# A change to a kernel

A Trainium2 kernel in raw Bass. Each change is traced through the code before it is run; then its result is given, and at the end why.

## The inputs

From the reference program:

~~~python
kernel_name = 'mk_adaln_ffn_d1_seqx_r2_54912a'
_drawn_inputs = setup_inputs
def setup_inputs(seed: int=0):
    np.random.seed(seed)
    _w = jnp.asarray
    def _rec_inputs():
        import jax
        import jax.numpy as jnp
        _rk = jax.random.key(seed)
        x = -7.109e-05 + 0.9999 * jax.random.normal(jax.random.fold_in(_rk, 1), (8, 512, 512), jnp.float32)
        _lenS = 512 - jax.random.randint(jax.random.fold_in(_rk, 7), (8,), 0, max(1, 512 // 4) + 1, jnp.int32)
        _lenS2 = 512 - jax.random.randint(jax.random.fold_in(_rk, 8), (8,), 0, max(1, 512 // 4) + 1, jnp.int32)
        cond_512 = 0.0061147 + 1.02565 * jax.random.normal(jax.random.fold_in(_rk, 11), (8, 256), jnp.float32)
        return (x, cond_512)
    x, cond_512 = _rec_inputs()
    def _L0_cond_setup():
        import jax, jax.numpy as jnp
        import numpy as np
        W_DIM = 256
        CLAMP = 256.0
        key = jax.random.key(seed)
        ks = jax.random.split(key, 6)
        B, L, C = (8, 4096, 512)
        return {'x': jax.random.normal(ks[0], (B, L, C), dtype=jnp.float32), 'w': jax.random.normal(ks[1], (B, W_DIM), dtype=jnp.float32), 'weight': jax.random.normal(ks[2], (C, C), dtype=jnp.float32), 'bias': jax.random.normal(ks[3], (C,), dtype=jnp.float32), 'affine_w': jax.random.normal(ks[4], (C, W_DIM), dtype=jnp.float32), 'affine_b': jnp.ones((C,), dtype=jnp.float32)}
    _L0_cond_all = _L0_cond_setup()
    _L0_cond_in = {k: v for k, v in _L0_cond_all.items() if k in ('weight', 'bias', 'affine_w', 'affine_b')}
    del _L0_cond_all
    def _L0_ffn_setup():
        import jax, jax.numpy as jnp
        import numpy as np
        from math import ceil
        CAPACITY_FACTOR = 2.0
        MIN_CAPACITY = 4
        key = jax.random.key(seed)
        ks = jax.random.split(key, 4)
        B, S, D, Di, E = (4, 1024, 512, 2048, 8)
        x = jax.random.normal(ks[0], (B, S, D), dtype=jnp.float32)
        Wr = jax.random.normal(ks[1], (D, E), dtype=jnp.float32) * D ** (-0.5)
        W1 = jax.random.normal(ks[2], (E, D, Di), dtype=jnp.float32) * D ** (-0.5)
        b1 = jnp.zeros((E, Di), dtype=jnp.float32)
        W2 = jax.random.normal(ks[3], (E, Di, D), dtype=jnp.float32) * Di ** (-0.5)
        b2 = jnp.zeros((E, D), dtype=jnp.float32)
        return {'x': x, 'Wr': Wr, 'W1': W1, 'b1': b1, 'W2': W2, 'b2': b2}
    _L0_ffn_all = _L0_ffn_setup()
    _L0_ffn_in = {k: v for k, v in _L0_ffn_all.items() if k in ('Wr', 'W1', 'b1', 'W2', 'b2')}
    del _L0_ffn_all
    return {'x': x, 'cond_512': cond_512, 'L0_cond_weight': _L0_cond_in['weight'], 'L0_cond_bias': _L0_cond_in['bias'], 'L0_cond_affine_w': _L0_cond_in['affine_w'], 'L0_cond_affine_b': _L0_cond_in['affine_b'], 'L0_ffn_Wr': _L0_ffn_in['Wr'], 'L0_ffn_W1': _L0_ffn_in['W1'], 'L0_ffn_b1': _L0_ffn_in['b1'], 'L0_ffn_W2': _L0_ffn_in['W2'], 'L0_ffn_b2': _L0_ffn_in['b2']}
def setup_inputs(seed=0):
    import zlib
    import numpy as np
    out = dict(_drawn_inputs(seed))
    spreads = {'L0_cond_affine_b': (1.0, 0.2), 'L0_ffn_b1': (0.0, 0.272), 'L0_ffn_b2': (0.0, 0.1)}
    factors = {}
    for name, (base, spread) in spreads.items():
        noise = np.random.default_rng([zlib.crc32(name.encode()), seed]).standard_normal(out[name].shape)
        drawn = base * np.exp(spread * noise) if base else spread * noise
        out[name] = jnp.asarray(drawn.astype(out[name].dtype))
    for name, factor in factors.items():
        out[name] = (out[name] * factor).astype(out[name].dtype)
    return out
~~~

## The kernel

This version passes the check below. Parts that the changes do not touch are left out, as marked.

~~~python
import concourse.bass as bass
from concourse import mybir
from contextlib import ExitStack
def adaln_moe_kernel(nc, xT, x, condT, WT, biasT, affWT, affbT, WrT, W1, b1T, W2, b2, out):
    f32 = mybir.dt.float32
    f32r = mybir.dt.float32r
    bf16 = mybir.dt.bfloat16
    i32 = mybir.dt.int32
    u32 = mybir.dt.uint32
    u16 = mybir.dt.uint16
    ALU = mybir.AluOpType
    ACT = mybir.ActivationFunctionType
# ... lines 13 to 15 left out
    E = 8
    K = 1024
    NJ = 16
    NBLK = 2 * NJ
    NX = E - 1
# ... lines 21 to 23 left out
    with ctx:
        def sb(name, shape, dt):
            return ctx.enter_context(nc.sbuf_tensor(name, shape, dt))
# ... lines 27 to 48 left out
        W1S = at("W1S", 96, [128, 3, 2, 512], f32r)
        W2S = at("W2S", 72, [128, 3, 2, 512], f32r)
        W1R = at("W1R", 84, [128, 3, 512], f32)
        W2R = at("W2R", 90, [128, 3, 512], f32)
        HS = at("HS", 148, [128, 3, 2, 512], f32r)
        HF = at("HF", 160, [128, 2, 512], f32)
        OB = at("OB", 164, [128, 4, 512], f32)
        BG0 = at("BG0", 132, [128, 4, 512], f32)
        XC = at("XC", 0, [128, 2, 2, 4, 512], f32r)
        YH = at("YH", 32, [128, 4, 512], f32r)
        YL = at("YL", 40, [128, 4, 512], f32r)
        WSQ = at("WSQ", 48, [128, 4, 512], f32)
        WHL = at("WHL", 56, [128, 2, 4, 512], f32r)
        YT = [at("YT0", 128, [128, 4, 512], f32), at("YT1", 136, [128, 4, 512], f32)]
        WTraw = at("WTraw", 144, [128, 4, 512], f32)[:, :, :]
        AWT = at("AWT", 152, [128, 2, 512], f32)[:, :, :]
        XB = [at(f"XB{i}", 156 + 8 * i, [128, 4, 512], f32)[:, :, :] for i in range(2)]
        B2 = sb("B2", [128, 2, 512], f32)
        RH = sb("RH", [128, 5, NT, 8], bf16)
        V = sb("V", [128, 5, NT, 8], bf16)
        HM = sb("HM", [128, NT, 8], bf16)
        S = sb("S", [128, NT, E], f32)
        S2 = sb("S2", [128, 256], f32)
        slo = sb("slo", [128, NT, E], i32)
        shi = sb("shi", [128, NT, E], i32)
        ident = sb("ident", [128, 128], f32)
        io128 = sb("io128", [128, 128], f32)
        BO = sb("BO", [128, 128], bf16)
        TRI = sb("TRI", [128, 128], bf16)
        b1 = sb("b1", [128, E * NJ], f32)
        idx = sb("idx", [128, E, 8], u32)
        G = sb("G", [128, E, 8], f32)
        cand = sb("cand", [128, 4], i32)
        cnext = sb("cnext", [128, 4, 4], i32)
        cnt = sb("cnt", [128, 3], bf16)
        r1 = sb("r1", [128, 4], bf16)
        affb = sb("affb", [128, 4], f32)
# ... lines 86 to 97 stand in the diff
        gtab = sb("gtab", [128, 2], f32)
        mx = sb("mx", [128, 4], f32)
        lg = sb("lg", [128, 4, E], f32)
        ex = sb("ex", [128, 4, E], f32)
        sm = sb("sm", [128, 4], f32)
        rs = sb("rs", [128, 4], f32)
        SC = OB[:, :, :].rearrange("p c n -> p (c n)")
        sg, se, mg, me, junk = (SC[:, 256 * i:256 * i + 256] for i in range(5))
        SQ = SC[:, 0:1024]
        S2h = SC[:, 1280:1408].bitcast(bf16)
        sa = YL[:, 2, 0:256]
        sbq = YL[:, 3, 0:256]
        sr = WSQ[:, 2, 0:256]
        sr2 = WSQ[:, 2, 256:512]
        XW = XF[:, :, :].rearrange("p a n -> p (a n)")
        taken = [0]
        def early(dims, dt):
            n = 1
            for d in dims:
                n *= d
            words = (n + 1) // 2 if dt == bf16 else n
            v = XW[:, taken[0]:taken[0] + words]
            taken[0] += words
            v = v if dt == f32 else v.bitcast(dt)
            v = v[:, 0:n]
            if len(dims) == 2:
                v = v.rearrange("p (a b) -> p a b", a=dims[0])
            return v
        sty2 = early([4, NB], f32)
        dv = early([4, NB], f32)
        dsq = early([4, NB], f32)
        dr = early([4, NB], f32)
        de = early([4, NB], f32)
        Jm = early([128], i32)
        slo0 = early([NT], i32)
        shi0 = early([NT], i32)
        J8 = early([8], i32)
        TT = early([11, 8], i32)
        C0 = early([8], i32)
        CN = early([8, 8], i32)
        ge0 = early([7, NT], bf16)
        cnt0 = early([7], bf16)
        mge = early([2, NT], bf16)
        sc0 = early([2 * NT], f32)
        sw0 = early([2, NT], f32)
        sl0 = early([NT], i32)
        nsl0 = sb("nsl0", [128, NT], f32)
# ... lines 145 to 152 stand in the diff
        Pt = ctx.enter_context(nc.psum_tensor("Pt", [128, 4, 512], f32))
        BB = [BBt[:, i, :] for i in range(4)]
        TB, IB = Pt[:, 0, :], Pt[:, 1, :]
        AB = [Pt[:, 2, :], Pt[:, 3, :]]
        def list_bank(e):
            return IB if e < 2 else (Pt, BBt)[1][:, PD, :]
        YP = [WSQ[:, :, :].rearrange("p c n -> p (c n)").bitcast(u16).rearrange("p (t k n) -> p t k n", t=4, k=8),
              XU[:, :, :, :]]
        def planes(b, h, c):
            return YP[b % 2][:, :, 4 * h + c, :]
        def words(b, c):
            return YT[b % 2][:, c, :].bitcast(u16).rearrange("p (t n h) -> p t n h", t=4, h=2)
        def wt(hl, c):
            return WHL[:, hl, c, :]
        def halves(n):
            return XF[:, n % 2, :].bitcast(u16).rearrange("p (n h) -> p n h", h=2)
        def x_block(t):
            return 6 + 2 * t
        def asf(ap):
            return ap.bitcast(f32)
        PROD = {1: (1, 1), 2: (2, 2), 3: (6, 0), 4: (0, 6), 5: (3, 4), 6: (4, 5), 7: (5, 3)}
        def wslot(g):
            return RG[:, g % 2, :].rearrange("p (l w n) -> p l w n", l=2, w=7)
        def w2slot(j):
            return RG[:, j % 2, 0:1024].rearrange("p (l n) -> p l n", l=2)
        def hslot(j):
            return RG[:, j % 2, 1024:3072].rearrange("p (l n) -> p l n", l=2)
        XFB = XF[:, :, :].rearrange("p a (b n) -> p (a b) n", b=2)
        P1C, U3 = PU[:, 0, :], PU[:, 1, :]
        def U2(g):
            return PU[:, 2 + g % 2, :]
        def hcol(t):
            return 512 + 128 * t if t < 4 else 128 * (t - 4)
        def raw_released(eng, u):
            n, k = u // 16, u % 16
            if k < 8:
                eng.wait_ge(s_wlr, 8 * n + k + 1)
# ... lines 190 to 196 left out
        s_cst = sem("s_cst")
# ... lines 198 to 222 left out
        s_l1 = sem("s_l1")
# ... lines 224 to 246 left out
        s_p = sem("s_p")
# ... lines 248 to 298 left out
        def _(eng):
# ... lines 300 to 331 left out
            def load_b2(e):
                eng.dma_start(B2[:, e % 2, :], b2[e:e + 1, :].broadcast_to([128, 512])).then_inc(s_b2[e % 2], 16)
# ... lines 334 to 378 left out
                load_w2(i)
                if i < 7:
                    transposes(i + 1)
                if i == 25:
                    for r in range(8, 12):
                        transposes(r)
                if i in (28, 30):
                    transposes(12 + i - 28)
                    transposes(13 + i - 28)
            for u in range(3):
                load_raw(u)
            for n in range(NX):
                for k in range(16):
                    u = 16 * n + k
                    if u >= 3:
                        load_raw(u)
                    if k == 4 and n + 1 < NX:
                        eng.wait_ge(s_bg, 4 + 8 * n)
                        load_b2(n + 2)
                    if n + 1 < NX and k >= 13:
                        for q in ((0, 1, 2, 3), (4, 5), (6, 7))[k - 13]:
                            transposes(16 + 8 * n + q)
            for i in range(4):
                eng.wait_ge(s_yd[i], 16 * 8)
            eng.wait_ge(s_sc, 16 * (8 + 8 * NX))
        @block.gpsimd
        def _(eng):
            eng.memset(ident[:, :], 0.0).then_inc(s_p, 1)
            eng.wait_ge(s_p, 1)
            eng.affine_select(out=ident[:, :], in_=ident[:, :], compare_op=ALU.not_equal, fill=1.0,
                              base=0, pattern=[[-1, 128]], channel_multiplier=1).then_inc(s_id, 1)
            eng.memset(gtab[:, :], 0.0).then_inc(s_cst, 1)
            eng.iota(io128[:, :], pattern=[[1, 128]], base=0, channel_multiplier=0,
                     allow_small_or_imprecise_dtypes=True).then_inc(s_cst, 1)
            eng.iota(Jt[:, :], pattern=[[1, 128]], base=128, channel_multiplier=-1).then_inc(s_cst, 1)
            eng.iota(V[:, 0, :, :], pattern=[[0, 256]], base=0, channel_multiplier=1,
                     allow_small_or_imprecise_dtypes=True).then_inc(s_cst, 1)
# ... lines 416 to 449 stand in the diff
            eng.tensor_tensor(RH[:, :, :, :], V[:, :, :, 0:1].broadcast_to([128, 5, NT, 8]),
                              HM[:, None, :, :].broadcast_to([128, 5, NT, 8]), ALU.mult).then_inc(s_R, 1)
            def gather(r, e, c):
                if r >= 4:
                    eng.wait_ge(s_xt[r % 4], 16 * (r // 4))
                eng.indirect_dma_start(
                    XR[:, r % 4, :], None, y_d[:, :],
                    bass.IndirectOffsetOnAxis(idx[:, e, c:c + 1], 0),
                    bounds_check=NT * 128 - 1, oob_is_err=True).then_inc(s_gat[r % 4], 16)
            def gather_pairs(n):
                eng.wait_ge(s_idx, n + 2)
                if n:
                    eng.wait_ge(s_hlo, 16 * n - 14)
                for m in range(4):
                    gather(8 + 8 * n + 2 * m, n + 1, 4 + m)
                    gather(9 + 8 * n + 2 * m, n + 1, m)
            def scatter(k, e, c, src):
                eng.wait_ge(s_ob, k + 1)
                eng.indirect_dma_start(
                    out[:, :], bass.IndirectOffsetOnAxis(idx[:, e, c:c + 1], 0),
                    src, None,
                    bounds_check=NT * 128 - 1, oob_is_err=True,
                    compute_op=ALU.add).then_inc(s_sc, 16)
            for i in range(4):
                eng.wait_ge(s_yd[i], 16 * 8)
            eng.wait_ge(s_idx, 1)
            for c in range(8):
                gather(c, 0, c)
            for i in range(4):
                eng.wait_ge(s_xt[i], 32)
            for q in range(4):
                eng.wait_ge(s_A, 8 + 2 * q)
                eng.dma_start(out[1024 * q:1024 * q + 1024, :], x[1024 * q:1024 * q + 1024, :]).then_inc(s_o0, 16)
            eng.wait_ge(s_o0, 64)
            for t in range(4):
                scatter(t, 0, t, OB[:, t, :])
            gather_pairs(0)
            eng.wait_ge(s_sc, 64)
            for t in range(4):
                scatter(4 + t, 0, 4 + t, OB[:, t, :])
            for n in range(NX):
                if n + 1 < NX:
                    gather_pairs(n + 1)
                eng.wait_ge(s_sc, 16 * (8 + 8 * n))
                for t in range(8):
                    scatter(8 + 8 * n + t, n + 1, t, OBx[:, t, :])
        @block.scalar
        def _(eng):
            def xm_hi(b, cs):
                eng.wait_ge(s_x[b % 2], 16 * ((b + 1) // 2))
                if b >= 2:
                    eng.wait_ge(s_cp, 4 * (b - 1))
                for c in cs:
                    eng.activation(XC[:, b % 2, 0, c, :], XB[b % 2][:, c, :], ACT.Copy,
                                   scale=sty[:, c, b:b + 1]).then_inc(s_xmh, 1)
            def evac(b, o):
                eng.wait_ge(s_cp, 4 * b + o + 1)
                if b >= 2:
                    eng.wait_ge(s_yl, 4 * (b - 1))
                eng.activation(YT[b % 2][:, o, :], BB[o][:, :], ACT.Identity,
                               scale=dco[:, o, b:b + 1], bias=biasc[:, o:o + 1]).then_inc(s_ce, 1)
            def y_hi(b, c):
                if b and c == 0:
                    eng.wait_ge(s_rp, b)
                eng.wait_ge(s_cl, 4 * b + c + 1)
                eng.activation(YH[:, c, :], YT[b % 2][:, c, :], ACT.Copy).then_inc(s_yh, 1)
            def upper(b, c):
                if b >= 2 and c == 0:
                    for t in range(4):
                        eng.wait_ge(s_rt[t], 16 * (b - 1))
                eng.wait_ge(s_cl, 4 * b + c + 1)
                eng.activation(planes(b, 0, c), words(b, c)[:, :, :, 1], ACT.Copy).then_inc(s_pu, 1)
            def l1(b):
# ... lines 523 to 529 stand in the diff
            for c in range(4):
                eng.wait_ge(s_wt[c], 16)
                eng.activation(wt(0, c), WTraw[:, c, :], ACT.Copy).then_inc(s_wth, 1)
                eng.wait_ge(s_sty, c + 1)
                eng.wait_ge(s_x0[c], 16)
                eng.activation(XC[:, 0, 0, c, :], XB[0][:, c, :], ACT.Copy,
                               scale=sty[:, c, 0:1]).then_inc(s_xmh, 1)
            eng.activation(WSQ[:, :, :], WTraw[:, :, :], ACT.Square).then_inc(s_wsq, 1)
            xm_hi(1, (0, 1, 2, 3))
            eng.wait_ge(s_c["small"], 16)
            eng.activation(RW[:, :, 0:E], wr[:, :, :], ACT.Copy).then_inc(s_wr, 1)
            eng.wait_ge(s_id, 1)
            eng.activation(IR[:, :], ident[:, :], ACT.Copy).then_inc(s_idr, 1)
            eng.wait_ge(s_dvv, 1)
            eng.activation(dsq[:, :, :], dv[:, :, :], ACT.Sqrt).then_inc(s_dsq, 1)
            eng.wait_ge(s_dco, 1)
            eng.wait_ge(s_c["bias"], 16)
            for b in range(NB):
                evac(b, 0)
                if b:
                    upper(b - 1, 2)
                    upper(b - 1, 3)
                evac(b, 1)
                if b:
                    l1(b - 1)
                if 0 < b < NB - 1:
                    xm_hi(b + 1, (0, 1))
                evac(b, 2)
                if b == 0:
                    evac(b, 3)
                for c in range(3):
                    y_hi(b, c)
                if 0 < b < NB - 1:
                    xm_hi(b + 1, (2, 3))
                if b:
                    exps(b - 1)
                    evac(b, 3)
                y_hi(b, 3)
# ... lines 568 to 573 left out
            def w1_hi(i):
# ... lines 575 to 577 left out
                eng.activation(W1S[:, i % 3, 0, :], W1R[:, i % 3, :], ACT.Copy).then_inc(s_w1h, 1)
            def w2_hi(i):
# ... lines 580 to 584 left out
                eng.activation(W2S[:, i % 3, 0, :], W2R[:, i % 3, :], ACT.Copy).then_inc(s_w2h, 1)
            def x_upper(r):
# ... lines 587 to 594 left out
                eng.activation(halves(r)[:, :, 1], XU[:, r % 4, 0:4, :].rearrange("p c n -> p (c n)"),
                               ACT.Copy).then_inc(s_it, 1)
            def x_hi(n):
# ... lines 598 to 600 left out
                eng.activation(XT0[n // 4][:, 0, :, 128 * t:128 * t + 128],
                               XF[:, n % 2, :].rearrange("p (c n) -> p c n", c=4), ACT.Copy).then_inc(s_xh, 1)
            def xp_hi(M):
# ... lines 604 to 613 left out
                eng.activation(XT[:, 0:3, 0, :, q], XFB[:, 1:4, :].rearrange("p b (k n) -> p b k n", k=2),
                               ACT.Copy).then_inc(s_xhr, 1)
                eng.wait_ge(s_T, M + 1)
                eng.activation(XT[:, 3:7, 0, :, q], TT4[:, :, :].rearrange("p b (k n) -> p b k n", k=2),
                               ACT.Copy).then_inc(s_xht, 1)
            def hi_raw(g):
# ... lines 620 to 631 left out
                eng.activation(wslot(g)[:, 0, 0:3, :], RAW[:, u % 3, 1:4, :], ACT.Copy).then_inc(s_whr, 1)
            def hi_S(g):
# ... lines 634 to 636 left out
                eng.activation(wslot(g)[:, 0, 3:7, :], ST[:, :, :], ACT.Copy).then_inc(s_whs, 1)
            def copy_p1(g):
# ... lines 639 to 641 left out
                eng.activation(P1C, (Pt, BBt)[g % 2][:, PA, :], ACT.Copy).then_inc(s_cp1, 1)
# ... lines 643 to 657 left out
            def chunk_hi(jj):
# ... lines 659 to 667 left out
                eng.activation(w2slot(j)[:, 0, :], RAW[:, u % 3, :, :].rearrange("p b n -> p (b n)")
                               [:, 512 * (j % 2):512 * (j % 2) + 512], ACT.Copy).then_inc(s_v2h, 1)
                eng.wait_ge(s_gdb, 8 * n + j // 2 + 1)
                eng.wait_ge(s_gca, 8 * n + j // 2 + 1)
                eng.activation(hslot(j)[:, 0, :], H[:, j, :], ACT.Copy).then_inc(s_hh, 1)
            def gated_bias(n, t):
# ... lines 674 to 677 left out
                eng.activation(BGx[:, t, :], B2[:, e % 2, :], ACT.Copy, scale=G[:, e, t:t + 1]).then_inc(s_bg, 1)
            eng.wait_ge(s_cst, 5)
# ... lines 680 to 719 left out
            for t in range(4):
                eng.activation(BG0[:, t, :], B2[:, 0, :], ACT.Copy, scale=G[:, 0, 4 + t:5 + t]).then_inc(s_bg, 1)
# ... lines 722 to 745 left out
                        for t in range(4):
                            gated_bias(n, 4 * (j - 14) + t)
                if n + 1 < NX:
                    hi_raw(8 * n + 8)
                    hi_S(8 * n + 8)
        @block.vector
        def _(eng):
            chain = [0]
            def link(ins):
                chain[0] += 1
                ins.then_inc(s_v, 1)
                eng.wait_ge(s_v, chain[0])
            eng.wait_ge(s_c["aff"], 48)
            def style(c):
                eng.wait_ge(s_sp, c + 1)
                eng.scalar_tensor_tensor(sty[:, c, :], (TB, IB, *AB)[c][:, 0:8], 1.0 / 16.0,
                                         affb[:, c:c + 1].broadcast_to([128, NB]), ALU.mult, ALU.add).then_inc(s_sty, 1)
            def xm_lo_chunk(b, c):
                eng.wait_ge(s_xmh, 4 * b + c + 1)
                eng.scalar_tensor_tensor(XC[:, b % 2, 1, c, :], XB[b % 2][:, c, :], sty[:, c, b:b + 1],
                                         asf(XC[:, b % 2, 0, c, :]), ALU.mult, ALU.subtract).then_inc(s_xml, 1)
            for c in range(4):
                eng.wait_ge(s_wt[c], 16)
                eng.wait_ge(s_wth, c + 1)
                if c == 0:
                    style(0)
                eng.tensor_tensor(wt(1, c), WTraw[:, c, :], asf(wt(0, c)), ALU.subtract).then_inc(s_wtl, 1)
                if c == 0:
                    for k in range(1, 4):
                        style(k)
                    eng.wait_ge(s_sty, 4)
                eng.wait_ge(s_x0[c], 16)
                xm_lo_chunk(0, c)
                if c == 0:
                    eng.tensor_tensor(sty2[:, :, :], sty[:, :, :], sty[:, :, :], ALU.mult).then_inc(s_sty, 1)
            def xm_lo(b, cs):
                eng.wait_ge(s_x[b % 2], 16 * ((b + 1) // 2))
# ... lines 783 to 789 stand in the diff
            link(eng.tensor_scalar(BOS[:, :], BO[:, :], 2.0 ** 64, None, ALU.mult))
            eng.tensor_scalar(DT[:, :], Jt[:, :], 128.0, -1.0, ALU.is_lt, ALU.mult)
            eng.memset(TT[:, 10, :], 0)
            eng.memset(sw0[:, :, :], 0.0)
            for m in range(10):
                last = eng.tensor_scalar(TT[:, m, :], J8[:, :], 27 - 3 * m, None, ALU.logical_shift_left)
            link(last)
            eng.wait_ge(s_wr, 1)
            eng.tensor_tensor(RW[:, :, E:2 * E], wr[:, :, :], asf(RW[:, :, 0:E]),
                              ALU.subtract).then_inc(s_wr, 1)
            eng.wait_ge(s_dp, 16)
            eng.tensor_scalar(dv[:, :, :], TB[:, 0:32].rearrange("p (c b) -> p c b", c=4), 1e-8, None,
                              ALU.add).then_inc(s_dvv, 1)
            eng.wait_ge(s_dsq, 1)
            link(eng.reciprocal(dr[:, :, :], dsq[:, :, :]))
            link(eng.tensor_tensor(de[:, :, :], dv[:, :, :], dr[:, :, :], ALU.mult))
            link(eng.tensor_tensor(de[:, :, :], de[:, :, :], dr[:, :, :], ALU.mult))
            link(eng.tensor_scalar(de[:, :, :], de[:, :, :], -0.5, 1.5, ALU.mult, ALU.add))
            eng.tensor_tensor(dco[:, :, :], dr[:, :, :], de[:, :, :], ALU.mult).then_inc(s_dco, 1)
            def clip(b, o):
                eng.wait_ge(s_ce, 4 * b + o + 1)
                yv = YT[b % 2][:, o, :]
                eng.tensor_scalar(yv, yv, -CLAMP, CLAMP, ALU.max, ALU.min).then_inc(s_cl, 1)
            def y_lo(b, c):
                eng.wait_ge(s_yh, 4 * b + c + 1)
                eng.tensor_tensor(YL[:, c, :], YT[b % 2][:, c, :], asf(YH[:, c, :]),
                                  ALU.subtract).then_inc(s_yl, 1)
            def lower(b, c):
                if b >= 2 and c == 0:
                    for t in range(4):
                        eng.wait_ge(s_rt[t], 16 * (b - 1))
                eng.wait_ge(s_cl, 4 * b + c + 1)
                eng.tensor_copy(planes(b, 1, c), words(b, c)[:, :, :, 0]).then_inc(s_pl, 1)
            def softmax(q):
                eng.wait_ge(s_lt, q + 1)
                lt = AB[q % 2][:, 0:4 * E].rearrange("p (t e) -> p t e", t=4)
                link(eng.tensor_reduce(mx[:, :], lt, AX.X, ALU.max))
                if q:
                    eng.wait_ge(s_ex, q)
                eng.tensor_tensor(lg[:, :, :], lt, mx[:, :, None].broadcast_to([128, 4, E]),
# ... lines 830 to 833 left out
                eng.tensor_tensor(S[:, 4 * q:4 * q + 4, :], ex[:, :, :],
                                  rs[:, :, None].broadcast_to([128, 4, E]), ALU.mult).then_inc(s_S, 1)
# ... lines 836 to 863 left out
            for m in range(10):
                link(eng.tensor_tensor(ge0[:, :, :], S0[:, None, :].broadcast_to([128, 7, NT]),
                                       C0f[:, 1:8, None].broadcast_to([128, 7, NT]), ALU.is_ge))
                with nc.allow_low_precision(reason="counts up to 32 are exact"):
                    eng.tensor_reduce(cnt0[:, :], ge0[:, :, :], AX.X, ALU.add).then_inc(s_cnt0, 1)
                eng.tensor_tensor(CN[:, :, :], C0[:, :, None].broadcast_to([128, 8, 8]),
                                  TT[:, m + 1:m + 2, :].broadcast_to([128, 8, 8]), ALU.bitwise_or).then_inc(s_v, 1)
# ... lines 871 to 873 left out
                link(eng.tensor_tensor(CNf[:, 1:8, :], (IB, AB[0])[m % 2][:, 0:7, None].broadcast_to([128, 7, 8]),
# ... lines 875 to 888 left out
            def prepare():
# ... lines 890 to 892 left out
                link(eng.tensor_copy(S2[:, :], TB[:, 0:256]))
                link(eng.tensor_copy(S2h.bitcast(u16), S2[:, :].bitcast(u16)[:, 1::2]))
            def count(n):
                step = 1 << (28 - 2 * n)
                fine = step < 1 << 16
                for k in range(1, 4):
                    dst = (junk, sg, se)[k - 1]
                    last = eng.tensor_scalar(dst if fine else dst[:, 0:128].bitcast(bf16), S2[:, :] if fine else S2h, candf[:, k:k + 1], None, ALU.is_ge, ALU.add,
# ... lines 901 to 906 left out
            def select(n):
                eng.wait_ge(s_pc, n + 1)
                eng.wait_ge(s_v, chain[0])
                link(eng.tensor_tensor(cnextf[:, 1:4, :], (IB, TB)[n % 2][:, 0:3, None].broadcast_to([128, 3, 4]),
# ... lines 911 to 926 left out
            def offsets():
                eng.wait_ge(s_off, 1)
                for h in range(2):
                    q = slice(128 * h, 128 * h + 128)
                    eng.scalar_tensor_tensor(sa[:, q], sg[:, q], IB[:, h:h + 1], mg[:, q], ALU.add, ALU.mult)
                    eng.scalar_tensor_tensor(sbq[:, q], se[:, q], IB[:, 2 + h:3 + h], me[:, q],
                                             ALU.add, ALU.mult).then_inc(s_slot, 1)
            def slots():
                eng.wait_ge(s_slt, 1)
                bits = TB[:, 0:256].bitcast(i32)
# ... lines 937 to 950 left out
            def build_rhs(e):
# ... lines 952 to 954 left out
                eng.tensor_tensor(HM[:, :, :], hi.broadcast_to([128, NT, 8]),
                                  io128[:, None, 0:8].broadcast_to([128, NT, 8]), ALU.is_equal).then_inc(s_hm, 1)
# ... lines 957 to 959 left out
                eng.tensor_tensor(RH[:, :, :, :], V[:, :, :, e:e + 1].broadcast_to([128, 5, NT, 8]),
                                  HM[:, None, :, :].broadcast_to([128, 5, NT, 8]), ALU.mult).then_inc(s_R, 1)
            def build_oh(e, q):
# ... lines 963 to 966 left out
                eng.tensor_tensor((OH0 if e < 2 else OHx)[:, q, :, :],
                                  (slo[:, 8 * q:8 * q + 8, e:e + 1] if e else
                                   slo0[:, 8 * q:8 * q + 8, None]).broadcast_to([128, 8, 128]),
                                  io128[:, None, :].broadcast_to([128, 8, 128]), ALU.is_equal).then_inc(s_oh, 1)
# ... lines 971 to 980 left out
            def w1_lo(i):
                eng.wait_ge(s_w1h, i + 1)
                eng.tensor_tensor(W1S[:, i % 3, 1, :], W1R[:, i % 3, :], asf(W1S[:, i % 3, 0, :]),
                                  ALU.subtract).then_inc(s_w1l, 1)
            def w2_lo(i):
                eng.wait_ge(s_w2h, i + 1)
                eng.tensor_tensor(W2S[:, i % 3, 1, :], W2R[:, i % 3, :], asf(W2S[:, i % 3, 0, :]),
# ... lines 988 to 1000 left out
            def x_lo(n):
                eng.wait_ge(s_xh, n + 1)
                q = slice(128 * (n % 4), 128 * (n % 4) + 128)
                eng.tensor_tensor(XT0[n // 4][:, 1, :, q], XF[:, n % 2, :].rearrange("p (c n) -> p c n", c=4),
                                  asf(XT0[n // 4][:, 0, :, q]), ALU.subtract).then_inc(s_xl, 1)
            def xp_sums(M):
# ... lines 1007 to 1011 left out
                link(eng.tensor_tensor(TT4[:, 0:2, :], XFB[:, 0:1, :].broadcast_to([128, 2, 256]), XFB[:, 1:3, :],
# ... lines 1013 to 1015 left out
            def xp_lo(M):
                q = slice(128 * (M % 4), 128 * (M % 4) + 128)
                eng.wait_ge(s_xhr, M + 1)
                eng.tensor_tensor(XT[:, 0:3, 1, :, q], XFB[:, 1:4, :].rearrange("p b (k n) -> p b k n", k=2),
                                  asf(XT[:, 0:3, 0, :, q]), ALU.subtract).then_inc(s_xlr, 1)
                eng.wait_ge(s_xht, M + 1)
                eng.wait_ge(s_T, M + 1)
                eng.tensor_tensor(XT[:, 3:7, 1, :, q], TT4[:, :, :].rearrange("p b (k n) -> p b k n", k=2),
                                  asf(XT[:, 3:7, 0, :, q]), ALU.subtract).then_inc(s_xlt, 1)
# ... lines 1025 to 1039 left out
            def lo_raw(g):
                u = g + 8 * (g // 8)
                eng.wait_ge(s_whr, g + 1)
                eng.tensor_tensor(wslot(g)[:, 1, 0:3, :], RAW[:, u % 3, 1:4, :], asf(wslot(g)[:, 0, 0:3, :]),
                                  ALU.subtract).then_inc(s_wlr, 1)
            def lo_S(g):
                eng.wait_ge(s_whs, g + 1)
                eng.wait_ge(s_sS, g + 1)
                eng.tensor_tensor(wslot(g)[:, 1, 3:7, :], ST[:, :, :], asf(wslot(g)[:, 0, 3:7, :]),
# ... lines 1049 to 1058 left out
            def c22_c21(g):
                eng.wait_ge(s_P[4], g + 1)
                eng.wait_ge(s_u3, g + 1)
                eng.tensor_tensor(banks(g)[:, PB:PD + 1, :], banks(g)[:, PC:PD + 1:2, :],
                                  U3[:, None, :].broadcast_to([128, 2, 512]), ALU.add).then_inc(s_cc, 1)
# ... lines 1064 to 1067 left out
            def chunk_lo(jj):
# ... lines 1069 to 1071 left out
                eng.tensor_tensor(w2slot(j)[:, 1, :], RAW[:, u % 3, :, :].rearrange("p b n -> p (b n)")
                                  [:, 512 * (j % 2):512 * (j % 2) + 512], asf(w2slot(j)[:, 0, :]),
                                  ALU.subtract).then_inc(s_v2l, 1)
                eng.wait_ge(s_hh, jj + 1)
                eng.tensor_tensor(hslot(j)[:, 1, :], H[:, j, :], asf(hslot(j)[:, 0, :]),
# ... lines 1077 to 1116 left out
            for i in range(NBLK):
# ... lines 1118 to 1121 left out
                eng.tensor_tensor(HS[:, i % 3, 1, :], HF[:, i % 2, :], asf(HS[:, i % 3, 0, :]),
# ... lines 1123 to 1155 left out
            for n in range(NX):
                for k in range(8):
# ... lines 1158 to 1166 left out
                    if k == 5 and n + 2 < E:
# ... lines 1168 to 1173 left out
                    if n + 2 < E and 1 <= k <= 4:
# ... lines 1175 to 1179 left out
                for j in range(1, 16):
                    chunk_lo(16 * n + j)
                    if n + 3 < E and j == 3:
# ... lines 1183 to 1200 left out
        def _(eng):
            mm = nc.tensor.matmul
            eng.wait_ge(s_c["aff"], 48)
            for c in range(4):
                for k in range(2):
                    last = mm((TB, IB, *AB)[c][:, 0:8], AWT[:, k, 128 * c:128 * c + 128], cT[:, k, :],
# ... lines 1207 to 1209 left out
            for n in range(3):
                mm(BB[0][:, 0:128], ident[:, :], ident[:, :], start=True, stop=True)
            def demod(n):
                o, c = n // 4, n % 4
                if n == 0:
                    eng.wait_ge(s_wsq, 1)
                    eng.wait_ge(s_sty, 5)
                mm(TB[:, 8 * o:8 * o + 8], WSQ[:, c, 128 * o:128 * o + 128], sty2[:, c, :],
                   start=(c == 0), stop=(c == 3)).then_inc(s_dp, 1)
            def cond(b, o, cs):
                if b and cs[0] == 0:
                    eng.wait_ge(s_ce, 4 * (b - 1) + o + 1)
                for c in cs:
                    if o == 0:
                        eng.wait_ge(s_xmh, 4 * b + c + 1)
                        eng.wait_ge(s_xml, 4 * b + c + 1)
                    for n, (a, d) in enumerate(((0, 0), (0, 1), (1, 0))):
                        last = mm(BB[o][:, :], wt(a, c)[:, 128 * o:128 * o + 128], XC[:, b % 2, d, c, :],
                                  start=(c == 0 and n == 0), stop=(c == 3 and n == 2))
                if cs[-1] == 3:
                    last.then_inc(s_cp, 1)
            def cond0():
                for c in range(4):
                    eng.wait_ge(s_xmh, c + 1)
                    eng.wait_ge(s_wtl, c + 1)
                    eng.wait_ge(s_xml, c + 1)
                    for o in range(4):
                        for n, (a, d) in enumerate(((0, 0), (0, 1), (1, 0))):
                            last = mm(BB[o][:, :], wt(a, c)[:, 128 * o:128 * o + 128], XC[:, 0, d, c, :],
                                      start=(c == 0 and n == 0), stop=(c == 3 and n == 2))
                            k = 12 * (c - 2) + 3 * o + n
                            if 0 <= k < 16:
                                demod(k)
                        if c == 3:
                            last.then_inc(s_cp, 1)
            def router(b):
                if b == 0:
                    eng.wait_ge(s_wr, 2)
                    eng.wait_ge(s_dvv, 1)
                if b >= 2:
                    eng.wait_ge(s_l1, b - 1)
                for c in range(4):
# ... lines 1252 to 1263 stand in the diff
                for t in range(4):
                    last = mm(AB[b % 2][:, E * t:E * t + E], L1[:, 128 * t:128 * t + 128], PS[:, :],
                              start=True, stop=True)
                last.then_inc(s_lt, 1)
            cond0()
            for b in range(1, NB):
                cond(b, 0, (0, 1, 2, 3))
                cond(b, 1, (0, 1, 2, 3))
                router(b - 1)
                cond(b, 2, (0, 1, 2, 3))
                router_t(b - 1)
                cond(b, 3, (0, 1, 2, 3))
            router(NB - 1)
# ... lines 1277 to 1284 stand in the diff
            mk = mge[:, :, :].rearrange("p k t -> p (k t)")
            mm(AB[1][:, 0:2 * NT], ON[:, :], mk, start=True, stop=True)
            mm(AB[1][:, 2 * NT:4 * NT], DT[:, :], mk, start=True, stop=True).then_inc(s_rk0, 1)
            def to_rows():
                for h in range(2):
                    last = nc.tensor.transpose(TB[:, 128 * h:128 * h + 128],
                                               S[:, 16 * h:16 * h + 16, :].rearrange("p t e -> p (t e)"),
                                               ident[:, :])
                last.then_inc(s_s2t, 1)
            def count(n):
# ... lines 1295 to 1302 stand in the diff
                eng.wait_ge(s_rr, 1)
                mm(IB[:, 0:4], TRI[:, :], r1[:, 0:4], start=True, stop=False)
                mm(IB[:, 1:4:2], BO[:, :], r1[:, 0:4:2], start=False, stop=False)
                mm(IB[:, 2:4], BO[:, :], r1[:, 0:1].broadcast_to([128, 2]), start=False, stop=False)
                mm(IB[:, 2:4], BO[:, :], r1[:, 1:2].broadcast_to([128, 2]), start=False, stop=True).then_inc(s_off, 1)
            def slots():
                for h in range(2):
                    for n in range(2):
                        mm(TB[:, 128 * h:128 * h + 128], ones[:, :], kmag[:, n, :], start=(n == 0), stop=False)
                    eng.wait_ge(s_slot, h + 1)
                    for n, v in enumerate((sa, sbq)):
                        last = mm(TB[:, 128 * h:128 * h + 128], v[:, 128 * h:128 * h + 128], IR[:, :],
                                  start=False, stop=(n == 1))
                last.then_inc(s_slt, 1)
            def search(i):
                if 3 <= i <= 15:
                    count(i - 1)
                if i == 16:
                    offsets()
                if i == 17:
                    slots()
            def lists(e, q):
                if q == 0:
                    eng.wait_ge(s_R, e + 1)
                    if e:
                        eng.wait_ge(s_imc, e)
                if (e, q) == (0, 3):
                    eng.wait_ge(s_oha, 1)
                else:
                    eng.wait_ge(s_oh, 4 * e + q + (e == 0))
                for k in range(8):
                    t = 8 * q + k
                    last = mm(list_bank(e)[:, 0:40].rearrange("p (v h) -> p v h", v=5),
                              (OH0 if e < 2 else OHx)[:, q, :, :][:, k, :],
                              RH[:, :, t, :], start=(t == 0), stop=(t == NT - 1))
                last.then_inc(s_im, 1)
            def all_lists(e):
                for q in range(4):
                    lists(e, q)
            def A(i):
# ... lines 1343 to 1350 left out
                for c in range(4):
                    for n, (a, d) in enumerate(((0, 0), (0, 1), (1, 0))):
                        last = mm(AB[i % 2][:, :], W1S[:, i % 3, a, 128 * c:128 * c + 128], XT0[u][:, d, c, :],
                                  start=(c == 0 and n == 0), stop=(c == 3 and n == 2))
                last.then_inc(s_A, 1)
            def A_pair(i, t):
# ... lines 1357 to 1361 left out
                for n, (c, a, d) in enumerate(order):
                    if n == 8:
                        eng.wait_ge(s_xl, t + 2)
                    last = mm(AB[i][:, q], W1S[:, i, a, 128 * c:128 * c + 128], XT0[0][:, d, c, q],
# ... lines 1366 to 1368 left out
            def B_last():
# ... lines 1370 to 1374 left out
                for t in range(4):
                    for i in (NBLK - 2, NBLK - 1):
                        for n, (a, d) in enumerate(((0, 0), (0, 1), (1, 0))):
                            last = mm(BB[t][:, :], HS[:, i % 3, a, 128 * t:128 * t + 128], W2S[:, i % 3, d, :],
# ... lines 1379 to 1382 left out
            def B(i):
# ... lines 1384 to 1388 left out
                for t in range(4):
                    if j == 0 and u:
                        eng.wait_ge(s_ev, 4 * (u - 1) + t + 1)
                    for n, (a, d) in enumerate(((0, 0), (0, 1), (1, 0))):
                        last = mm(BB[t][:, :], HS[:, i % 3, a, 128 * t:128 * t + 128], W2S[:, i % 3, d, :],
# ... lines 1394 to 1397 left out
            def product(g, i, bank, begins):
                w, b = PROD[i]
                for k in range(2):
                    for m, (a, d) in enumerate(((0, 0), (0, 1), (1, 0))):
                        last = mm((Pt, BBt)[g % 2][:, bank, :], wslot(g)[:, a, w, 128 * k:128 * k + 128],
# ... lines 1403 to 1441 left out
            def chunk(jj, tiles):
# ... lines 1443 to 1447 left out
                for t in tiles:
# ... lines 1449 to 1451 left out
                    for m, (a, d) in enumerate(((0, 0), (0, 1), (1, 0))):
                        last = mm((Pt, BBt)[t // 4][:, t % 4, :], hslot(j)[:, a, hcol(t):hcol(t) + 128],
# ... lines 1454 to 1463 left out
            for n in range(14):
                mm(AB[0][:, :], IR[:, :], YH[:, n % 4, :], start=True, stop=True)
# ... lines 1466 to 1478 left out
            for n in range(NX):
                for k in range(8):
# ... lines 1481 to 1487 left out
                    if k == 5 and n + 2 < E:
# ... lines 1489 to 1492 left out
                    if k == 5 and n + 2 < E:
# ... lines 1494 to 1534 left out
~~~

## The check

Each version is built for the chip and then run in the instruction-level simulator with its race detector on. The run must end, and the outputs must be finite and agree with the reference within bounds. A version can fail by a data race, a semaphore race, a deadlock, NaN or inf, wrong values, a read of memory that it has not written, or a refusal by the build. The simulator fills memory that was never written with NaN and refuses most reads of bytes that still belong to an earlier tile. The race detector takes semaphore waits and drains, with what follows from them, as order. Queue order serves between TensorE's matmuls and transposes, except in the row-tile case below; on another engine it does not order a compute instruction's write after an earlier compute instruction's read, whatever the distance. It also counts as data races, when nothing orders them, two engines on one PSUM bank and 32-partition quadrant, reads included; two matmuls from different row tiles of one tiling mode into one bank and quadrant; and two Pool instructions in which different Q7 cores both read or both write the same 16 partitions, the cores being counted from each operand's start partition. A wait on an engine's compute instruction covers its earlier compute instructions. Most reads of SBUF or PSUM bytes last written under another tensor's name are refused, padding included.

## Change 1, to the kernel above

~~~diff
--- before.py
+++ after.py
@@ -86,12 +86,12 @@
         biasc = sb("biasc", [128, 4], f32)
         wr = sb("wr", [128, 4, E], f32)
         IR = sb("IR", [128, 128], f32r)
-        RW = sb("RW", [128, 4, 2 * E], f32r)
-        L1 = sb("L1", [2 * E, 512], f32)
-        PS = sb("PS", [2 * E, E], f32)
+        RW = sb("RW", [128, 4, 128], f32r)
+        L1 = sb("L1", [128, 512], f32)
+        PS = sb("PS", [128, E], f32)
         BOS = sb("BOS", [128, 128], bf16)
-        KR = sb("KR", [1, 128], bf16)
-        KC = sb("KC", [1, 2], bf16)
+        KCB = sb("KCB", [128, 3], bf16)
+        KC0 = sb("KC0", [128, 7], bf16)
         cT = sb("cT", [128, 2, NB], f32)
         sty = sb("sty", [128, 4, NB], f32)
         dco = sb("dco", [128, 4, NB], f32)
@@ -145,8 +145,8 @@
         ON = early([128], bf16)
         OS = early([128], bf16)
         DT = early([128], bf16)
-        ones = sb("ones", [1, 128], bf16)
-        kmag = sb("kmag", [1, 2, 128], bf16)
+        ones = sb("ones", [128, 128], bf16)
+        kmag = sb("kmag", [128, 2, 128], bf16)
         Jt = sb("Jt", [128, 128], i32)
         PC, PB, PD, PA = 0, 1, 2, 3
         BBt = ctx.enter_context(nc.psum_tensor("BBt", [128, 4, 512], f32))
@@ -416,34 +416,37 @@
             eng.iota(V[:, 1, :, :], pattern=[[128, NT], [0, 8]], base=0, channel_multiplier=0,
                      allow_small_or_imprecise_dtypes=True).then_inc(s_cst, 1)
             eng.memset(PS[:, :], 0.0).then_inc(s_p, 1)
-            eng.wait_ge(s_p, 2)
-            eng.affine_select(out=PS[:, :], in_=PS[:, :], compare_op=ALU.not_equal, fill=1.0,
-                              base=0, pattern=[[-1, E]], channel_multiplier=1).then_inc(s_p, 1)
-            eng.wait_ge(s_p, 3)
-            eng.affine_select(out=PS[:, :], in_=PS[:, :], compare_op=ALU.not_equal, fill=1.0,
-                              base=-E, pattern=[[-1, E]], channel_multiplier=1).then_inc(s_cst, 1)
-            eng.memset(KR[:, :], 2.0 ** 64).then_inc(s_cst, 1)
-            eng.memset(KC[:, 0:1], -float(K)).then_inc(s_cst, 1)
+            eng.memset(asf(RW[:, :, 2 * E:128]), 0.0).then_inc(s_cst, 1)
+            for h in range(2):
+                eng.wait_ge(s_p, 2 + h)
+                eng.affine_select(out=PS[:, :], in_=PS[:, :], compare_op=ALU.not_equal, fill=1.0,
+                                  base=-E * h, pattern=[[-1, E]], channel_multiplier=1).then_inc(s_p, 1)
+            eng.memset(KCB[:, :], -float(K) / 16.0).then_inc(s_p, 1)
+            eng.memset(KC0[:, :], -float(K) / 128.0).then_inc(s_p, 1)
+            eng.wait_ge(s_p, 6)
+            eng.affine_select(out=KCB[:, :], in_=KCB[:, :], compare_op=ALU.is_ge, fill=0.5 - float(K) / 16.0,
+                              base=-8, pattern=[[0, 3]], channel_multiplier=1).then_inc(s_cst, 1)
+            eng.affine_select(out=KC0[:, :], in_=KC0[:, :], compare_op=ALU.is_ge, fill=0.5 - float(K) / 128.0,
+                              base=-1, pattern=[[0, 7]], channel_multiplier=1).then_inc(s_cst, 1)
             eng.memset(ones[:, :], 1.0).then_inc(s_cst, 1)
             eng.memset(ON[:, :], 1.0).then_inc(s_cst, 1)
             eng.memset(OS[:, :], 2.0 ** 64).then_inc(s_cst, 1)
             eng.iota(J8[:, :], pattern=[[1, 8]], base=0, channel_multiplier=0).then_inc(s_cst, 1)
-            eng.memset(kmag[:, 0, :], 2.0 ** 23).then_inc(s_cst, 1)
-            eng.memset(kmag[:, 1, :], -1.0).then_inc(s_cst, 1)
-            eng.memset(KC[:, 1:2], 0.5).then_inc(s_cst, 1)
+            eng.memset(kmag[:, 0, :], 2.0 ** 16).then_inc(s_cst, 1)
+            eng.memset(kmag[:, 1, :], -1.0 / 128.0).then_inc(s_cst, 1)
             Sf = S[:, :, :].rearrange("p t e -> p (t e)")
             Vf = [V[:, i, :, :].rearrange("p t e -> p (t e)") for i in range(5)]
             eng.wait_ge(s_S, NB)
             for t in range(4):
                 eng.wait_ge(s_rt[t], 16 * (NB - 1))
             eng.tensor_copy(Vf[2], Sf).then_inc(s_p, 1)
-            eng.wait_ge(s_p, 4)
+            eng.wait_ge(s_p, 7)
             eng.tensor_tensor(sr, Sf, Vf[2], ALU.subtract).then_inc(s_p, 1)
-            eng.wait_ge(s_p, 5)
+            eng.wait_ge(s_p, 8)
             eng.tensor_copy(Vf[3], sr).then_inc(s_p, 1)
-            eng.wait_ge(s_p, 6)
+            eng.wait_ge(s_p, 9)
             eng.tensor_tensor(sr2, sr, Vf[3], ALU.subtract).then_inc(s_p, 1)
-            eng.wait_ge(s_p, 7)
+            eng.wait_ge(s_p, 10)
             eng.tensor_copy(Vf[4], sr2).then_inc(s_V, 1)
             eng.wait_ge(s_hm, 1)
             eng.wait_ge(s_V, 1)
@@ -523,7 +526,7 @@
                 eng.wait_ge(s_rp, b + 1)
                 if b:
                     eng.wait_ge(s_lt, b)
-                eng.activation(L1[:, :], (TB, IB)[b % 2][0:2 * E, :], ACT.Copy).then_inc(s_l1, 1)
+                eng.activation(L1[:, :], (TB, IB)[b % 2][:, :], ACT.Copy).then_inc(s_l1, 1)
             def exps(b):
                 eng.wait_ge(s_lg, b + 1)
                 eng.activation(ex[:, :, :], lg[:, :, :], ACT.Exp).then_inc(s_ex, 1)
@@ -783,7 +786,7 @@
                 for c in cs:
                     xm_lo_chunk(b, c)
             xm_lo(1, (0, 1, 2, 3))
-            eng.wait_ge(s_cst, 15)
+            eng.wait_ge(s_cst, 14)
             link(eng.tensor_scalar(Jm[:, :], Jt[:, :], 7, None, ALU.bitwise_and))
             link(eng.tensor_scalar(BO[:, :], Jm[:, :], 0.0, None, ALU.is_equal))
             link(eng.scalar_tensor_tensor(TRI[:, :], Jt[:, :], 128.0, BO[:, :], ALU.is_gt, ALU.mult))
@@ -1252,12 +1255,12 @@
                     eng.wait_ge(s_yh, 4 * b + c + 1)
                     eng.wait_ge(s_yl, 4 * b + c + 1)
                     for n, Y in enumerate((YH, YL)):
-                        last = mm((TB, IB)[b % 2][0:2 * E, :], RW[:, c, :], Y[:, c, :],
+                        last = mm((TB, IB)[b % 2][:, :], RW[:, c, :], Y[:, c, :],
                                   start=(c == 0 and n == 0), stop=(c == 3 and n == 1))
                 last.then_inc(s_rp, 1)
             def router_t(b):
                 if b == 0:
-                    eng.wait_ge(s_cst, 15)
+                    eng.wait_ge(s_cst, 14)
                 if b >= 2:
                     eng.wait_ge(s_lg, b - 1)
                 eng.wait_ge(s_l1, b + 1)
@@ -1277,8 +1280,7 @@
             router_t(NB - 1)
             for m in range(10):
                 pc = (IB, AB[0])[m % 2][:, 0:7]
-                for i in range(2):
-                    mm(pc, KR[:, :], KC[:, i:i + 1].broadcast_to([1, 7]), start=(i == 0), stop=False)
+                mm(pc, OS[:, :], KC0[:, :], start=True, stop=False)
                 eng.wait_ge(s_cnt0, m + 1)
                 mm(pc, OS[:, :], cnt0[:, :], start=False, stop=True).then_inc(s_pc0, 1)
             eng.wait_ge(s_m0, 1)
@@ -1295,8 +1297,7 @@
                 if n == 0:
                     eng.wait_ge(s_imc, 1)
                 pc = (IB, TB)[n % 2][:, 0:3]
-                for i in range(2):
-                    mm(pc, KR[:, :], KC[:, i:i + 1].broadcast_to([1, 3]), start=(i == 0), stop=False)
+                mm(pc, BOS[:, :], KCB[:, :], start=True, stop=False)
                 eng.wait_ge(s_cnt, n + 1)
                 mm(pc, BOS[:, :], cnt[:, :], start=False, stop=True).then_inc(s_pc, 1)
             def offsets():
~~~

### Trace

1. The diff, hunk by hunk.
 - Declarations: `RW` grows from 16 to 128 columns. `L1` and `PS` grow from 16 to 128 partitions. `KR` and `KC` give way to `KCB` [128,3] and `KC0` [128,7] in bf16.
 - `ones` and `kmag` go from 1 to 128 partitions.
 - Pool setup: a new memset of `asf(RW[:, :, 16:128])`, two affine_selects on `PS` in a loop, new memsets and selects for `KCB` and `KC0`, new `kmag` constants, and renumbered `s_p` waits.
 - ACT `l1`: reads all 128 partitions of TB or IB.
 - DVE and PE: `s_cst` 15 becomes 14.
 - PE `router`: writes all 128 partitions of TB or IB.
 - PE search loops: the two K=1 matmuls become one K=128 matmul (`OS`×`KC0`, `BOS`×`KCB`).

2. Count of `s_cst`. Printed increments: gtab 1, io128 2, Jt 3, V0 4, V1 5, RW memset 6, KCB select 7, KC0 select 8, ones 9, ON 10, OS 11, J8 12, kmag0 13, kmag1 14. The total is 14, and both printed waits ask for 14. ACT's `eng.wait_ge(s_cst, 5)` still covers the first five. The second PS select moved from `s_cst` to `s_p`. Is PS still covered? Pool executes `wait_ge(s_p, 6)` before the increment to 7, so a wait for 14 implies that both selects are done.

3. Count of `s_p`. ident memset 1, PS memset 2, h=0 waits for 2 and makes 3, h=1 waits for 3 and makes 4, KCB memset 5, KC0 memset 6, wait 6. Later Vf[2] makes 7 (wait 7), sr 8 (wait 8), Vf[3] 9 (wait 9), sr2 10 (wait 10). Every wait equals the running total at its point, and all printed increments come from Pool. No wait is short, and none exceeds what earlier instructions supply.

4. In-place selects on Pool. `PS` is read and rewritten twice, each time after a wait on the previous writer. `KCB` and `KC0` are rewritten after 6, which covers both memsets. All these operands start at partition 0, so core k keeps partitions 16k to 16k+15. The Trainium skill says consecutive Pool instructions are no barrier between cores; here the waits exist anyway.

5. Who writes `RW` before `router(0)` reads it? Columns 0:8 come from ACT (`s_wr` 1), 8:16 from DVE (`s_wr` 2), 16:128 from Pool (`s_cst` 6). Does PE have an edge to the Pool memset? `router(0)` waits only `s_wr` 2 and `s_dvv` 1. The DVE instruction that makes `s_wr` 2 is issued after DVE's `wait_ge(s_cst, 14)`, so `s_wr` 2 implies the memset. The three writers use disjoint columns. The memset covers `:, :, 16:128` for all four c, so no column is left NaN.

6. Is the memset a legal producer for an f32r operand? It writes through `asf`, a float32 bitcast of the same tensor, so the tensor name stays `RW`. Zero is the same in both formats. Every other printed writer of an f32r operand uses an f32r output. The Trainium skill does not say that a producer must write in f32r, so this stays a residual doubt about the builder.

7. `router` output. lhsT `RW[:, c, :]` is [128,128], rhs is [128,512], and the output is one 2 KiB bank over 128 partitions: legal. Rows 16 to 127 of the product are 0 × Y. Y is clipped to ±CLAMP and its low part is finite, so these rows are 0.

8. Do the extra quadrants of TB and IB meet another user?
 - b=0, TB: demod wrote it, DVE reads it for `dv`, and `wait_ge(s_dvv, 1)` follows.
 - b=1, IB: the earlier reader is `style(1)`, which DVE finished before `s_dvv`.
 - b=2, TB: `s_l1` ≥ 1 means ACT has read it. b=7, IB: `s_l1` ≥ 6 covers l1(5), which read IB.
 Quadrant 0 was already in use under these same waits, and they order whole instructions, so they serve the other three quadrants as well.

9. `l1` and `router_t`. L1 [128,512] is written whole. `wait_ge(s_lt, b)` protects the previous reads, and PE waits `s_l1` b+1. The matmul has K=128: rows 0 to 7 of PS are the identity, rows 8 to 15 the identity again, and rows 16 to 127 are zero from the memset. The selects put 1 where p−j=0 and where p−8−j=0, nowhere else. The sum is high plus low, as before; 0×0 adds nothing.

10. `KC0` value. The old constant was 2^64·(−1024+0.5). The select keeps the input where p−1 ≥ 0 (the same keep-where-true sense that builds `ident`). Partition 0 becomes −7.5; partitions 1 to 127 stay −8. The column sum is −1024+0.5 = −1023.5, times 2^64 from OS. −7.5 and −8 are exact in bf16, and the sums are exact in fp32.

11. `KCB` value. Jt[p,i] = 128−p+i, so BO is 1 where i ≡ p mod 8, which gives 16 rows per output. Partitions below 8 become −63.5 and the rest stay −64. Each residue has exactly one partition below 8: 15·(−64)−63.5 = −1023.5. Exact again, and equal to the old value.

12. `slots`. 128·2^16 = 2^23, and 128·(−1/128) = −1. These match the old 2^23 and −1, with exact bf16 factors; 2^23−1 is exact in fp32. `ones` and `kmag` are memset over all 128 partitions, before `s_cst` 14.

13. Does the new first matmul read `OS` or `BOS` too early? In the m loop it precedes `s_cnt0`, but PE already passed `s_cst` 14 in `router_t(0)`, which covers OS and KC0. BOS is written by DVE before the RW low part, so PE's `s_wr` 2 covers it. OS lies in the XF overlay, and its last read is still the final m step, as before.

14. Bank reuse in the search. m=0, IB: `router_t(7)` waited `s_l1` 8, so l1(7) has read it. m=1, AB[0]: softmax(6) on DVE precedes `s_cnt0` 1, waited at m=0. m=2, IB: the m=0 read by DVE precedes `s_cnt0` 2. m=9, AB[0]: the m=7 read precedes `s_cnt0` 9. The start matmul stands where it stood; one start flag covers one group of two.

15. Space. RW grows by 1792 B per partition; KR and KC free about 260 B and KCB and KC0 take about 20. L1, PS, ones and kmag keep their bytes per partition. Net growth is near 1.5 KiB. The size of the `at` region is left out, so no total can be formed.

16. Weighing. Semaphore totals, constants and first writes all close. The riskiest new access is PE's read of `RW[:, :, 16:128]`, closed by DVE's `eng.wait_ge(s_cst, 14)` ahead of the second `s_wr` increment. What remains is builder acceptance of the float32 memset under an f32r matmul, and the unseen space total. The version is expected to pass.

Verdict before the run: it passes the check (chance of passing: 77 in 100).

### Result

The version passed the check.

## Why change 1 passed

A near version deadlocked:

~~~text
DeadlockException: Deadlock detected!
simulate(): machine quiescent with 18 timeline(s) still parked — deadlock:
  core 0 I-1034: parked on SemWait { wait: SyncWait { sync_type: semaphore, id: 136, ant_name: Some("s_S"), wait_mode: sem_ge_imm, wait_value: Some(8), wait_reg: None }, receive_overhead_ns: 8 }
  core 0 I-117: parked on SemWait { wait: SyncWait { sync_type: semaphore, id: 137, ant_name: Some("s_pu"), wait_mode: sem_ge_imm, wait_value: Some(4), wait_reg: None }, receive_overhead_ns: 0 }
  core 0 I-1628: parked on SemWait { wait: SyncWait { sync_type: semaphore, id: 120, ant_name: Some("s_dvv"), wait_mode: sem_ge_imm, wait_value: Some(1), wait_reg: None }, receive_overhead_ns: 8 }
[cut]
~~~

From that version to this one:

~~~diff
--- before.py
+++ after.py
@@ -787,5 +787,5 @@
                     xm_lo_chunk(b, c)
             xm_lo(1, (0, 1, 2, 3))
-            eng.wait_ge(s_cst, 15)
+            eng.wait_ge(s_cst, 14)
             link(eng.tensor_scalar(Jm[:, :], Jt[:, :], 7, None, ALU.bitwise_and))
             link(eng.tensor_scalar(BO[:, :], Jm[:, :], 0.0, None, ALU.is_equal))
@@ -1261,5 +1261,5 @@
             def router_t(b):
                 if b == 0:
-                    eng.wait_ge(s_cst, 15)
+                    eng.wait_ge(s_cst, 14)
                 if b >= 2:
                     eng.wait_ge(s_lg, b - 1)
~~~

The place most easily broken is the setup count on `s_cst`. The change drops the increments of `KR` and both `KC` memsets and moves the second `PS` select to `s_p`: four gone. It adds the `RW` memset, the `KCB` select and the `KC0` select: three new. The old total was 15; the new total is 14, and both waits read `eng.wait_ge(s_cst, 14)`.

The rule, from the code: a threshold above everything that can be added never clears. The near version differs only in asking for 15 at these two places. DVE would then stop after `xm_lo(1, ...)`, before the instruction that increments `s_dvv`. The message shows I-1628 parked on `s_dvv` ≥ 1, likely ACT ahead of the `dsq` Sqrt, and I-1034 parked on `s_S` ≥ 8, likely Pool, which waits for softmax results that DVE never writes.

At 14 the wait still covers all setup. Pool's `eng.wait_ge(s_p, 6)` stands before the `KCB` select, so both `PS` selects are done by then. DVE's wait precedes its increment of `s_wr` to 2, so `router(0)` reads `RW` columns 16 to 127 only after the zero memset. The replaced constant also holds: −7.5 − 127·8 = −1023.5, and 15·(−64) − 63.5 = −1023.5.

The trace in hindsight. Step 2 decided it: it lists all 14 increments and matches them to both waits, which is exactly the difference to the near version. Step 3 does the same for `s_p`, up to 10. No step's conclusion is false; only the wording of step 5 is too narrow, since `router(0)` also waits on `s_yh` and `s_yl`, which does not change its argument. Step 15 could form no total, because the size of the `at` region is left out; its net comes from printed shapes, and 1792 − 260 + 20 = 1552 B agrees with "near 1.5 KiB". Step 6 left the float32 memset under an f32r operand open; the pass settles that this builder accepts it, and that the space fits. The version was built for the chip but run only in the simulator, so the pass shows no result from a chip.

To carry over. When a change adds, drops or moves increments of a setup semaphore, recount the total and compare it with every wait on it, then check that instructions moved to another semaphore are still covered by those waits.
